# A change to a kernel

A Trainium2 kernel in raw Bass. Each change is traced through the code before it is run; then its result is given, and at the end why.

## The inputs

The reference program's inputs, by name, type and shape:

~~~text
x: float32 [16, 256, 512]
ctx_2048: float32 [16, 256, 512]
L0_attn_ln_gamma: float32 [512]
L0_attn_ln_beta: float32 [512]
L0_attn_W_in: float32 [1536, 512]
L0_attn_b_in: float32 [1536]
L0_attn_short_w: float32 [1536, 3]
L0_attn_short_b: float32 [1536]
L0_attn_k: float32 [512, 1024]
L0_attn_conv_bias: float32 [512]
L0_attn_W_out: float32 [512, 512]
L0_attn_b_out: float32 [512]
L0_xattn_ssm_kernel: float32 [32, 512]
L0_xattn_D: float32 [32]
L0_ffn_w1: float32 [2048, 512]
L0_ffn_w2: float32 [512, 2048]
~~~

## The kernel

This version passes the check below. Parts that the changes do not touch are left out, as marked.

~~~python
from contextlib import ExitStack
import concourse.bass as bass
from concourse import mybir
ALU = mybir.AluOpType
ACT = mybir.ActivationFunctionType
AX_X = mybir.AxisListType.X
F32 = mybir.dt.float32
F16 = mybir.dt.float16
BF16 = mybir.dt.bfloat16
U32 = mybir.dt.uint32
P = 128
T, B, D = 16, 256, 512
DC = D // P
E = 3 * D
EC = E // P
F = 2048
FC = F // P
TAPS = 3
WRAP = 2 * T
G8 = P // T
GROUPS = D // G8
HALF = B // P
QUAD = 4
NQ = T // QUAD
H, HD, L = 32, 8, 512
# ... lines 26 to 31 stand in the diff
TINY = 1e-30
HALF_ONE = 1536.0
LOW_HALF = 12582912.0 + 0x6600
def view(ap, offset, *dims):
    return bass.AP(ap.tensor, ap.offset + offset, [ap.ap[0], *[list(d) for d in dims]])
UNROLL = 4
def hyena_block(nc, w, early, dram):
# ... lines 39 to 41 left out
    X1, V, X0 = range(3)
# ... lines 43 to 48 left out
    PARTS = 4
    with ExitStack() as ctx:
        def sb(name, shape, dt=F32):
            return ctx.enter_context(nc.sbuf_tensor(name, shape, dt))
        def ps(name, shape, dt=F32):
            return ctx.enter_context(nc.psum_tensor(name, shape, dt))
        def sem(name):
            return ctx.enter_context(nc.semaphore(name))
        x_quad = sb("x_quad", [P, 2, QUAD, D])
# ... lines 58 to 62 left out
        conv_all = sb("conv_all", [P, 3, T, P])
        conv = [conv_all[:, n, :, :] for n in range(3)]
        v_tok = sb("v_tok", [P, P * T])
        v_ct = sb("v_ct", [P, T, P])
        y = sb("y", [P, DC, T, P])
        res, res_stored = early["res"], early["res_stored"]
# ... lines 69 to 78 left out
        ones = sb("ones", [P, P])
        sums = sb("sums", [P, 2, PARTS])
        total = sb("total", [P, 2])
        rms = sb("rms", [P, 2])
        wout_raw = view(v_tok[:, :], 0, (D, DC), (1, D))
        vectors = view(w["block_diag"][:, :, :], T * (DC - 1) * P, (D, 4), (1, D))
        gamma_bc, beta_bc = vectors[:, 0, :], vectors[:, 1, :]
        product = [vectors[:, 2, :], vectors[:, 3, :]]
# ... lines 87 to 99 stand in the diff
        x_rstd0 = sem("x_rstd0")
        x_rstd = sem("x_rstd")
        x_normed = sem("x_normed")
        x_turned = sem("x_turned")
# ... lines 104 to 111 left out
        vx_done = sem("vx_done")
        v_stored = sem("v_stored")
        v_loaded = sem("v_loaded")
        c_stored = sem("c_stored")
        c_loaded = sem("c_loaded")
        ch_full = sem("ch_full")
        ch_copied = sem("ch_copied")
        y_done = sem("y_done")
# ... lines 120 to 134 left out
        consts_made = sem("consts_made")
# ... lines 136 to 138 left out
        ssm_stored = sem("ssm_stored")
# ... lines 140 to 149 left out
        w_hi_done = sem("w_hi_done")
# ... lines 151 to 156 stand in the diff
        summed = sem("summed")
        mean_made = sem("mean_made")
        rms_made = sem("rms_made")
# ... lines 160 to 174 stand in the diff
        SCALE_AT = {2: 1, 7: 2, 12: 3}
        WOUT_AT = 2
        def raw_w_in(e):
            return view(x_quad[:, :, :, :], e * D, (1, D)) if e < 2 * QUAD else res[:, e - 2 * QUAD, :]
        FIRST_TURNS = KINDS + DC * NQ + DC + KINDS
# ... lines 180 to 203 left out
        with nc.Block() as block:
            @block.sync
            def _(sp):
# ... lines 207 to 212 left out
                def load_res(R):
                    hf, t = divmod(R, T)
                    if R >= 4:
                        sp.wait_ge(res_stored[R % 4], 16 * (R // 4))
                    sp.dma_start(res[:, R % 4, :], dram["x"][t, b_rows(hf), :]).then_inc(res_loaded[R % 4], 16)
# ... lines 218 to 221 left out
                def regroup(hf, cc):
                    ck = hf * DC + cc
                    vs = dram["v_scratch"]
                    half = T // 2
                    for pr in range(2):
                        if pr == 0 and ck >= 2:
                            sp.wait_ge(v_loaded, 16 * (ck - 1))
                        sp.wait_ge(vx_done, 2 * ck + pr + 1)
                        sp.dma_start(bass.AP(vs.tensor, (ck % 2) * P * T * P + (T - 1 - pr * half) * P, [[T * P, P], [-P, half], [1, P]]),
                                     conv[V][:, pr * half:(pr + 1) * half, :]).then_inc(v_stored, 16)
                    sp.wait_ge(v_stored, 2 * 16 * (ck + 1))
                    if ck >= 1:
                        sp.wait_ge(ch_full, chain_counts(hf, cc))
                    sp.dma_start(v_ct[:, :, :], bass.AP(vs.tensor, (ck % 2) * P * T * P, [[P, P], [G8 * T * P, T], [1, P]])).then_inc(v_loaded, 16)
                def bring_back(hf, cc):
                    cs = dram["c_scratch"]
                    k = hf * DC + cc
                    if k >= 1:
                        sp.wait_ge(c_loaded, 16 * k)
                    sp.wait_ge(ch_copied, 4 * (hf * DC + cc + 1))
                    sp.dma_start(bass.AP(cs.tensor, 0, [[P, P], [G8 * T * P, T], [1, P]]),
                                 v_tok[:, :].rearrange("p (g b) -> p g b", b=P)).then_inc(c_stored, 16)
                    if hf == 0:
                        sp.wait_ge(x_turned, DC * NQ)
                    else:
# ... lines 247 to 271 stand in the diff
                        sp.dma_start(raw_w_in(KINDS * cc + k), dram["W_in"][e * P:(e + 1) * P, :]).then_inc(win_loaded[cc], 16)
                load_w_in(0)
                for src, tile in ((dram["ln_beta"], beta_bc), (dram["ln_gamma"], gamma_bc)):
                    sp.dma_start(tile, bass.AP(src.tensor, 0, [[0, P], [1, D]])).then_inc(gb_loaded, 16)
# ... lines 276 to 312 left out
                load_quad(NQ + 1)
                sp.wait_ge(bd_zeroed, 2)
                fill_blocks(T * (DC - 1), T)
                bring_back(0, 1)
                regroup(0, 2)
# ... lines 318 to 349 stand in the diff
                    hf, q = divmod(Q, NQ)
                    if q == 0:
                        pe.wait_ge(ch_copied, 4 * hf * DC - 3 + dc)
# ... lines 353 to 399 left out
                            last = nc.tensor.matmul(turn_bank[(first + k) % 4][:, i, :], w["block_diag"][:, T * cc + j, :], v_ct[:, j, :],
                                                    start=True, stop=True)
# ... lines 402 to 419 left out
                def turn_w_in(cc):
                    for k in range(KINDS):
# ... lines 422 to 425 left out
                        elif cc >= 2 and k == 0:
                            pe.wait_ge(ch_copied, 4 * (cc - 1))
                        for dc in range(DC):
                            last = nc.tensor.transpose(w_bank(e)[:, dc, :], raw_w_in(e)[:, dc * P:(dc + 1) * P], w["ident"][:, :])
                        last.then_inc(w_turned, 1)
                def turn_w_out():
                    pe.wait_ge(wout_loaded, 16)
                    for j in range(DC):
                        pe.wait_ge(*turn_read(KINDS + DC * NQ + j - 4))
# ... lines 435 to 458 stand in the diff
                turn_quad(1)
                for hf in range(HALF):
                    for s in range(NSLOT):
                        slot(hf, s)
                        if hf == 0:
# ... lines 464 to 466 left out
                            if s == WOUT_AT:
# ... lines 468 to 473 stand in the diff
                                others = [(w_lo_done, KINDS * (cc + 2))] + [(wout_done, DC)] * (cc == 0)
                            elif hf > 0 and cc == 0:
                                quad = NQ * (hf + 1) - 1
                            if hf == 0 and cc == 0:
# ... lines 478 to 499 stand in the diff
                    q = Q % NQ
                    for dc in range(DC):
                        n = DC * Q + dc
                        act.wait_ge(x_turned, n + 1)
                        nc.scalar.copy(x_hi[:, dc, q * 512:(q + 1) * 512], x_bank(n)[:, :, :].rearrange("p t b -> p (t b)")).then_inc(x_hi_done, 1)
                def slot(hf, s):
# ... lines 506 to 509 left out
                    src = slot_bank[n % 2][:, :, :].rearrange("p q n -> p (q n)")
# ... lines 511 to 537 left out
                def scale_w_in(i):
                    act.wait_ge(unscales, i + 1)
                    for e in range(i * KINDS, (i + 1) * KINDS):
                        nc.scalar.activation(raw_w_in(e), raw_w_in(e), ACT.Copy, scale=row_inv[:, e:e + 1]).then_inc(win_scaled, 1)
                def copy_w_in(i):
                    for e in range(i * KINDS, (i + 1) * KINDS):
                        act.wait_ge(w_turned, e + 1)
                        nc.scalar.copy(w["w_hi"][:, :, e * P:(e + 1) * P], w_bank(e)[:, :, :]).then_inc(w_hi_done, 1)
                def copy_w_out():
                    for j in range(DC):
# ... lines 548 to 564 stand in the diff
                        bank = turn_bank[2 * (i % 2) + hh][:, :, :].rearrange("p a b -> p (a b)").bitcast(F16)
                        if i < PARTS:
                            out = view(w["w1_t"], (4 * i + 2 * hh) * P, (P, 2), (F, DC), (1, P))
# ... lines 568 to 574 stand in the diff
                split_hi(1)
                for hf in range(HALF):
                    for s in range(NSLOT):
                        slot(hf, s)
                        if hf == 0:
# ... lines 580 to 586 left out
                            if s in TURN_AT:
# ... lines 588 to 608 stand in the diff
            def _(dve):
# ... lines 610 to 694 left out
                    link(nc.vector.tensor_tensor(w["bias"][:, part], w["bias"][:, part], b_in_col[:, part], ALU.add))
# ... lines 696 to 698 left out
                def split_w_lo(i):
                    for e in range(i * KINDS, (i + 1) * KINDS):
                        dve.wait_ge(w_hi_done, e + 1)
                        nc.vector.tensor_tensor(w["w_lo"][:, :, e * P:(e + 1) * P], w_bank(e)[:, :, :],
                                                w["w_hi"][:, :, e * P:(e + 1) * P], ALU.subtract).then_inc(w_lo_done, 1)
                def long_kernels():
# ... lines 705 to 707 left out
                    link(nc.vector.tensor_copy(k_circle[:, :, T - 1:WRAP - 1], k_raw[:, :, 0:T]))
# ... lines 709 to 731 stand in the diff
                measure_w_in(0)
# ... lines 733 to 742 left out
                for hf in range(HALF):
                    more = hf + 1 < HALF
                    nxt = NQ * (hf + 1)
                    for s in range(NSLOT):
# ... lines 747 to 761 left out
                        elif s in (20, 21):
                            make_y(hf, s // 2 - 8, range(2 * (s % 2), 2 * (s % 2) + 2))
                        if more and s in QUAD_STATS_AT:
# ... lines 765 to 771 stand in the diff
                            norm_quad_stats(nxt + LATE_STATS_AT[t])
                        elif more and t in LATE_NORM_AT:
                            norm_quad(nxt + LATE_NORM_AT[t])
# ... lines 775 to 793 stand in the diff
                    pool.wait_ge(x_agg, QUAD * (Q + 1))
                    nc.gpsimd.tensor_scalar(rstd[:, Q, :], meanvar[:, Q, :, 1], EPS, None, ALU.add).then_inc(x_rstd0, 1)
                    pool.wait_ge(x_rstd0, Q + 1)
                    nc.gpsimd.tensor_tensor(rstd[:, Q, :], rstd[:, Q, :], w["neg_half"][:, 0:QUAD], ALU.pow).then_inc(x_rstd, 1)
                def res_rstd_of(R):
                    i = R % 2
                    pool.wait_ge(res_agg, R + 1)
# ... lines 801 to 804 left out
                    nc.gpsimd.tensor_tensor(r_rstd[:, i:i + 1], r_rstd[:, i:i + 1], w["neg_half"][:, 0:1], ALU.pow).then_inc(res_rstd, 1)
                def gamma_times(i):
                    for e in range(i * KINDS, (i + 1) * KINDS):
                        pool.wait_ge(beta_summed, e + 1)
                        nc.gpsimd.tensor_tensor(raw_w_in(e), raw_w_in(e), gamma_bc, ALU.mult).then_inc(times_gamma, 1)
                nc.gpsimd.memset(w["ident"][:, :], 0.0).then_inc(ident_made, 1)
                pool.wait_ge(ident_made, 1)
                nc.gpsimd.affine_select(out=w["ident"][:, :], in_=w["ident"][:, :], compare_op=ALU.not_equal, fill=1.0,
# ... lines 813 to 825 stand in the diff
                for i in range(1, DC):
                    gamma_times(i)
                pool.wait_ge(times_gamma, EC)
                nc.gpsimd.memset(w["block_diag"][:, T * (DC - 1):, :], 0.0).then_inc(bd_zeroed, 1)
                for hf in range(HALF):
                    more = hf + 1 < HALF
                    nxt = NQ * (hf + 1)
# ... lines 833 to 846 stand in the diff
        self.buf = c % 2
    def back(self, d):
        return Head(self.c - d, self.r)
    def exists(self):
        return self.r is not None or 0 <= self.c < H
    def count(self, per, j):
        v = per * self.c + j
        assert v >= 0
        return v if self.r is None else self.r * (UNROLL * per) + v
    def loads(self):
        v = 16 * (self.c // 2 + 1)
        return v if self.r is None else self.r * (8 * UNROLL) + v
    def index(self, engine):
        return self.c if self.r is None else engine.snap(self.r * UNROLL + self.c)
# ... lines 861 to 866 stand in the diff
def copy_twice(nc, out, bank):
    return nc.scalar.copy(out.rearrange("p n (r i) -> p n r i", r=2), view(bank, 0, (HD, LB * T), (0, 2), (1, HD)))
def near_pairs(nc, k, kx, kv):
    W2 = 2 * HD
    return nc.vector.tensor_tensor(view(kv, 0, (PAIRS, LB * T), (HD, 4), (1, HD)), view(k, 0, (HD, LB * T), (0, 4), (1, HD)),
                                   view(kx, 0, (W2, LB * T), (1, 4), (1, HD)), ALU.mult)
def far_pairs(nc, k, kx, kv):
# ... lines 874 to 880 stand in the diff
            return ctx.enter_context(nc.sbuf_tensor(name, shape, dt))
        def ps(name, shape, dt=F32):
            return ctx.enter_context(nc.psum_tensor(name, shape, dt))
        def sem(name):
# ... lines 885 to 891 stand in the diff
        z_up = sb("z_up", [P, 2, T, 4 * PLANE])
        z_dn = sb("z_dn", [P, 2, T, 4, HD])
# ... lines 894 to 919 left out
        o = sb("o", [P, 2, D])
        o_stats = sb("o_stats", [P, 6])
        o_mv = sb("o_mv", [P, 2])
        o_rstd = sb("o_rstd", [P, 1])
# ... lines 924 to 942 stand in the diff
        up2_done = sem("up2_done")
# ... lines 944 to 984 left out
        with nc.Block() as block:
            @block.sync
            def _(sp):
# ... lines 988 to 994 left out
                def load_x1(head):
                    start = load("x1_scratch", x1_tok, head, x1_loaded)
                    if head.c >= 2:
                        sp.wait_ge(x1_turned, head.back(2).count(1, 1))
                    start()
                def load_toep(head):
                    src = toeplitz(dram, head.index(sp))
# ... lines 1002 to 1008 left out
                def store(head):
                    dst = rows("out", head, sp)
                    sp.wait_ge(o_done, head.count(1, 1))
# ... lines 1012 to 1019 stand in the diff
                        load_x1(n.back(-2))
# ... lines 1021 to 1030 left out
            def _(pe):
                def turn_ctx(head):
# ... lines 1033 to 1035 left out
                    for lb in range(LB):
                        last = nc.tensor.transpose(ctx_bank[:, lb * P:(lb + 1) * P], ctx_rev[:, head.buf, lb * P:(lb + 1) * P], w["ident"][:, :])
                    last.then_inc(ctx_turned, 1)
                def turn_x1(head):
                    pe.wait_ge(x1_loaded[head.buf], head.loads())
                    if head.c >= 2:
                        pe.wait_ge(a_steps, head.back(2).count(3, 1))
                    elif head.c == 1:
                        pe.wait_ge(qx_done, 1)
                    for lb in range(LB):
# ... lines 1046 to 1051 stand in the diff
                            pe.wait_ge(kv_done, head.count(1, 1))
                        if tb >= 2:
                            pe.wait_ge(z_done, head.count(4, tb - 1))
                        elif head.c >= 1:
                            pe.wait_ge(z_done, head.back(1).count(4, tb + 3))
                    for sb_ in blocks:
                        for hh in range(2):
                            last = nc.tensor.matmul(view(conv_bank[tb % 2][:, hh, :], 0, (ROW64, T // 2), (1, PAIRS)),
# ... lines 1060 to 1071 left out
                        last = nc.tensor.transpose(back_bank[:, lb * P:(lb + 1) * P], att[:, head.buf, lb, :], w["ident"][:, :])
# ... lines 1073 to 1082 left out
                        last = nc.tensor.transpose(out[:, i * P:(i + 1) * P], hq_low[:, fc * P:(fc + 1) * P], w["ident16"][:, :])
# ... lines 1084 to 1098 left out
                        last = nc.tensor.transpose(out[:, dc * P:(dc + 1) * P], xq_low[:, dc * P:(dc + 1) * P], w["ident16"][:, :])
                    last.then_inc(xq_turned, 1)
                def ffn1(head, k):
# ... lines 1102 to 1113 left out
                    for dc in range(DC):
                        last = nc.tensor.matmul(bank[:, :], xq_t[:, dc, :], w["w1_t"][:, dc, k * 512:(k + 1) * 512],
                                                start=(dc == 0), stop=(dc == DC - 1))
# ... lines 1117 to 1122 stand in the diff
                        ffn1(h2, 0)
# ... lines 1124 to 1128 left out
                    if h2.exists():
                        ffn1(h2, 2)
# ... lines 1131 to 1138 stand in the diff
                        turn_back(h1)
# ... lines 1140 to 1308 left out
                    nc.vector.tensor_scalar(x_unscale[:, head.buf:head.buf + 1], x_step[:, :], w["inv_rms"][:, 0:1], None, ALU.mult).then_inc(xq_steps, 1)
# ... lines 1310 to 1319 left out
                    nc.vector.tensor_scalar(h_unscale[:, head.buf:head.buf + 1], h_step[:, :], w["inv_rms"][:, 1:2], None, ALU.mult).then_inc(hq_steps, 1)
# ... lines 1321 to 1405 left out
                    nc.gpsimd.tensor_tensor(a_rstd[:, :], a_rstd[:, :], w["neg_half"][:, 0:1], ALU.pow).then_inc(a_rstd1, 1)
# ... lines 1407 to 1415 left out
                    nc.gpsimd.tensor_tensor(o_rstd[:, :], o_rstd[:, :], w["neg_half"][:, 0:1], ALU.pow).then_inc(o_rstd1, 1)
# ... lines 1417 to 1434 left out
def build(nc, dram):
    with ExitStack() as ctx:
        def sb(name, shape, dt=F32):
# ... lines 1438 to 1444 stand in the diff
        w["w1_t"] = w["x_hi"][:, :, :]
        w["w2_t"] = w["x_lo"][:, :, :].rearrange("p c (k e) -> p (c k) e", e=D)
        early = {name: view(w["block_diag"][:, :, :], n * 2 * L, *dims) for n, (name, dims) in enumerate((
            ("ctx_tok", ((L, 2), (1, L))),
            ("ctx_rev", ((L, 2), (1, L))),
            ("toep", ((L, 2), (1, L))),
# ... lines 1451 to 1460 stand in the diff
            def sb_first(name, shape, dt=F32):
                return first.enter_context(nc.sbuf_tensor(name, shape, dt))
            w.update({
                "w_hi": sb_first("w_hi", [P, DC, E], F16), "w_lo": sb_first("w_lo", [P, DC, E], F16),
# ... lines 1465 to 1476 left out
def kernel(**inputs):
# ... lines 1478 to 1482 left out
    arrays, dram = {}, {}
    for name, short in _INPUTS.items():
        a = _np.ascontiguousarray(inputs[name])
        arrays[f"in_{short}"] = a
        dram[short] = nc.dram_tensor(f"in_{short}", a.shape, _mybir.dt.from_np(a.dtype), kind="ExternalInput").ap()
    dram["out"] = nc.dram_tensor("out_0", (T, B, D), F32, kind="ExternalOutput").ap()
    dram["k_scratch"] = nc.dram_tensor("k_scratch", (D, WRAP), F32).ap()
    dram["ssm_scratch"] = nc.dram_tensor("ssm_scratch", (H, TOEP), F32).ap()
    dram["c_scratch"] = nc.dram_tensor("c_scratch", (P, T, P), F32).ap()
    dram["v_scratch"] = nc.dram_tensor("v_scratch", (2, P, T, P), F32).ap()
    dram["x1_scratch"] = nc.dram_tensor("x1_scratch", (T, B, D), F32).ap()
# ... lines 1494 to 1496 left out
~~~

## The check

Each version is built for the chip and then run in the instruction-level simulator with its race detector on. The run must end, and the outputs must be finite and agree with the reference within bounds. A version can fail by a data race, a semaphore race, a deadlock, NaN or inf, wrong values, a read of memory that it has not written, or a refusal by the build. The simulator fills memory that was never written with NaN and refuses most reads of bytes that still belong to an earlier tile.

## Change 1, to the kernel above

~~~diff
--- before.py
+++ after.py
@@ -26,6 +26,7 @@
 LB = L // P
 PAIRS = 36
 TOEP = P + L
+ROW64 = 64
 EPS = 1e-5
 ROUND = 12582912.0
 QMAX = 127.0
@@ -87,13 +88,12 @@
         ssm_pad = view(conv_all[0:H, :, :, :], 2 * T * P, (1, TOEP))
         k_raw = view(conv_all[:, :, :, :], 2 * T * P + TOEP, (WRAP, DC), (1, WRAP))
         k_circle = view(conv_all[:, :, :, :], 2 * T * P + TOEP + DC * WRAP, (WRAP, DC), (1, WRAP))
-        part_raw = [view(x_quad[:, :, :, :], 0, (1, F)), view(x_quad[:, :, :, :], F, (1, F)),
-                    *[view(w[name][:, :, :].bitcast(F32), 0, (1, F)) for name in ("w_hi", "w_lo")], view(u[:, :, :], 0, (1, F)),
-                    *[view(conv_all[:, :, :, :], n * F, (1, F)) for n in range(3)]]
-        part_q = [view(v_ct[:, :, :].bitcast(F16), n * F, (1, F)) for n in range(2)]
-        squares = v_tok[:, :]
+        part_raw = [*[view(x_quad[:, :, :, :], n * F, (1, F)) for n in range(2)],
+                    *[view(conv_all[:, :, :, :], n * F, (1, F)) for n in (X1, V)],
+                    *[view(w[name][:, :, :].bitcast(F32), 0, (1, F)) for name in ("w_hi", "w_lo")],
+                    view(u[:, :, :], 0, (1, F)), view(conv_all[:, :, :, :], X0 * F, (1, F))]
+        turn_bank = [view(early["conv_bank"][i // 2][:, i % 2, :], 0, (P, 4), (1, P)) for i in range(4)]
         slot_bank = [ps(f"slot_bank{i}", [P, 2, 512]) for i in range(2)]
-        turn_bank = [ps(f"turn_bank{i}", [P, 4, P]) for i in range(4)]
         x_loaded = [sem(f"x_loaded{i}") for i in range(HALF * NQ)]
         x_stats = sem("x_stats")
         x_agg = sem("x_agg")
@@ -151,6 +151,7 @@
         w_lo_done = sem("w_lo_done")
         wout_done = sem("wout_done")
         taps_ready = sem("taps_ready")
+        stat_loaded = [sem(f"stat_loaded{i}") for i in range(2)]
         part_loaded = [sem(f"part_loaded{i}") for i in range(2 * PARTS)]
         squared = sem("squared")
         total_made = sem("total_made")
@@ -160,15 +161,16 @@
         inv_made = sem("inv_made")
         clipped = sem("clipped")
         rounded = sem("rounded")
-        ternary = sem("ternary")
         part_turned = sem("part_turned")
         part_done = sem("part_done")
         def quad_buf(Q):
             return y[:, Q, :, :].rearrange("p t b -> p (t b)").rearrange("p (t d) -> p t d", d=D) if Q < NQ else x_quad[:, Q % 2, :, :]
-        TOTAL_AT = {3: 0, 5: 1}
-        RMS_AT = {4: 0, 6: 1}
-        ROUND_AT = {5 + i: i for i in range(2 * PARTS)}
-        PART_AT = {7 + i: i for i in range(2 * PARTS)}
+        SQUARE_AT = {1: 0, 3: 1, 5: 2, 8: 3, 10: 4, 12: 5, 15: 6, 17: 7}
+        TOTAL_AT, SUM_MATRIX_AT, MEAN_AT, INVERSE_AT = 18, 19, 20, 21
+        ROUND_AT = {21: 0, 23: 1}
+        CLIP_AT = {i - 1: i for i in range(2, 2 * PARTS)}
+        PART_AT = {1 + i: i for i in range(2 * PARTS)}
+        CTX_AT, PAIRS_AT = 11, 12
         TURN_AT = {3: 1, 10: 2, 14: 3}
         SUM_AT = {0: 1, 5: 2, 10: 3}
         MEASURE_AT = {1: 1, 6: 2, 11: 3}
@@ -247,25 +249,32 @@
                         sp.wait_ge(out_full, T)
                     sp.wait_ge(c_stored, 16 * (k + 1))
                     sp.dma_start(y[:, cc, :, :], cs).then_inc(c_loaded, 16)
+                def part_source(i):
+                    if i < PARTS:
+                        return dram["w1"].rearrange("(q n p) d -> p q n d", p=P, q=PARTS)[:, i, :, :]
+                    return dram["w2"][(i - PARTS) * P:(i - PARTS + 1) * P, :]
+                def part_target(i, tile):
+                    return tile.rearrange("p (n d) -> p n d", d=D) if i < PARTS else tile
+                def load_stat(i):
+                    if i < 2:
+                        sp.wait_ge(x_turned, DC * (HALF * NQ - 1 + i))
+                    else:
+                        sp.wait_ge(squared, i - 1)
+                    sp.dma_start(part_target(i, part_raw[i % 2]), part_source(i)).then_inc(stat_loaded[i % 2], 16)
                 def load_part(i):
                     if i < 2:
-                        sp.wait_ge(x_turned, DC * (HALF * NQ - 1 + i))
+                        sp.wait_ge(squared, 2 * PARTS - 1 + i)
                     elif i == 2:
+                        sp.wait_ge(vx_done, 2 * HALF * DC)
+                    elif i == 3:
+                        sp.wait_ge(v_stored, 2 * 16 * HALF * DC)
+                    elif i == 4:
                         sp.wait_ge(slot_full, HALF * NSLOT)
-                    elif i == 4:
+                    elif i == 6:
                         sp.wait_ge(conv_done, HALF * NSLOT)
-                    elif i == 5:
-                        sp.wait_ge(vx_done, 2 * HALF * DC)
-                    elif i == 6:
-                        sp.wait_ge(v_stored, 2 * 16 * HALF * DC)
                     elif i == 7:
                         sp.wait_ge(y_done, 4 * HALF * DC)
-                    if i < PARTS:
-                        src = dram["w1"].rearrange("(q n p) d -> p q n d", p=P, q=PARTS)[:, i, :, :]
-                        dst = part_raw[i].rearrange("p (n d) -> p n d", d=D)
-                    else:
-                        src, dst = dram["w2"][(i - PARTS) * P:(i - PARTS + 1) * P, :], part_raw[i]
-                    sp.dma_start(dst, src).then_inc(part_loaded[i], 16)
+                    sp.dma_start(part_target(i, part_raw[i]), part_source(i)).then_inc(part_loaded[i], 16)
                 def load_w_in(cc):
                     for k in range(KINDS):
                         e = k * DC + cc
@@ -318,32 +327,52 @@
                 sp.wait_ge(w_turned, EC)
                 load_res(0)
                 load_res(1)
+                load_res(2)
                 bring_back(0, 2)
                 regroup(0, 3)
                 bring_back(0, 3)
                 for hf in range(HALF):
                     if hf + 1 == HALF:
+                        load_stat(0)
+                        load_stat(1)
+                        regroup(hf, 0)
+                        load_stat(2)
+                        load_stat(3)
+                        load_stat(4)
+                        bring_back(hf, 0)
+                        load_stat(5)
+                        regroup(hf, 1)
+                        load_stat(6)
+                        load_stat(7)
+                        bring_back(hf, 1)
+                        regroup(hf, 2)
                         load_part(0)
                         load_part(1)
-                        for cc in range(DC):
-                            regroup(hf, cc)
-                            bring_back(hf, cc)
-                        for i in range(2, 2 * PARTS - 1):
+                        bring_back(hf, 2)
+                        regroup(hf, 3)
+                        load_part(2)
+                        load_part(3)
+                        bring_back(hf, 3)
+                        for i in range(4, 2 * PARTS - 1):
                             load_part(i)
+                        sp.wait_ge(ch_full, 4 * HALF * DC)
+                        sp.wait_ge(ssm_stored, 16)
+                        for i in range(4):
+                            sp.wait_ge(res_stored[i], 16 * (T // 4))
+                        for h in range(2):
+                            heads = slice(h * HD, (h + 1) * HD)
+                            sp.dma_start(early["ctx_tok"][:, h, :], dram["ctx"][:, heads, :]).then_inc(early["ctx_loaded"][h], 16)
+                            sp.dma_start(early["toep"][:, h, :], toeplitz(dram, h)).then_inc(early["toep_loaded"][h], 16)
+                            sp.dma_start(early["x1_tok"][:, h, :], dram["x1_scratch"][:, heads, :]).then_inc(early["x1_loaded"][h], 16)
                     for t in range(T):
                         R = hf * T + t
-                        if R + 2 < HALF * T:
-                            load_res(R + 2)
+                        if R + 3 < HALF * T:
+                            load_res(R + 3)
                         store_res(R)
                         if hf + 1 < HALF and t in LOAD_QUAD_AT:
                             load_quad(NQ * (hf + 1) + LOAD_QUAD_AT[t])
                         if hf + 1 == HALF and t == 0:
                             load_part(2 * PARTS - 1)
-                            sp.wait_ge(ch_full, 4 * HALF * DC)
-                            sp.wait_ge(ssm_stored, 16)
-                            for h in range(2):
-                                sp.dma_start(early["ctx_tok"][:, h, :], dram["ctx"][:, h * HD:(h + 1) * HD, :]).then_inc(early["ctx_loaded"][h], 16)
-                                sp.dma_start(early["toep"][:, h, :], toeplitz(dram, h)).then_inc(early["toep_loaded"][h], 16)
             @block.tensor
             def _(pe):
                 def free_bank(Q, dc):
@@ -435,24 +464,39 @@
                         for dc in range(DC):
                             last = nc.tensor.transpose(wout_bank(j)[:, dc, :], wout_raw[:, j, dc * P:(dc + 1) * P], w["ident"][:, :])
                         last.then_inc(wout_turned, 1)
-                def sum_matrix(m):
-                    pe.wait_ge(total_made, m + 1)
-                    if m == 0:
-                        pe.wait_ge(consts_made, 2)
-                        pe.wait_ge(y_done, 4 * HALF * DC)
-                    nc.tensor.matmul(turn_bank[0][:, 0, m:m + 1], ones[:, :], total[:, m:m + 1], start=True, stop=True).then_inc(summed, 1)
+                def sum_matrix():
+                    pe.wait_ge(total_made, 1)
+                    pe.wait_ge(consts_made, 2)
+                    pe.wait_ge(ch_copied, 4 * (HALF * DC - 1))
+                    nc.tensor.matmul(turn_bank[0][:, 0, 0:2], ones[:, :], total[:, :], start=True, stop=True).then_inc(summed, 1)
                 def turn_part(i):
-                    pe.wait_ge(ternary, i + 1)
+                    pe.wait_ge(clipped, i + 1)
+                    low = view(part_raw[i].bitcast(F16), 0, (2, F))
                     for hh in range(2):
                         if i >= 2:
                             pe.wait_ge(part_done, 2 * (i - 2) + hh + 1)
-                        if i == 0 and hh == 0:
-                            pe.wait_ge(mean_made, 2)
+                        elif hh == 0:
+                            pe.wait_ge(ch_copied, 4 * HALF * DC)
                         out = turn_bank[2 * (i % 2) + hh][:, :, :].rearrange("p a b -> p (a b)").bitcast(F16)
                         for j in range(FC // 2):
-                            src = part_q[i % 2][:, (hh * FC // 2 + j) * P:(hh * FC // 2 + j + 1) * P]
-                            last = nc.tensor.transpose(out[:, j * P:(j + 1) * P], src, w["ident16"][:, :])
+                            fc = hh * FC // 2 + j
+                            last = nc.tensor.transpose(out[:, j * P:(j + 1) * P], low[:, fc * P:(fc + 1) * P], w["ident16"][:, :])
                         last.then_inc(part_turned, 1)
+                def turn_first_ctx():
+                    pe.wait_ge(early["ctx_reversed"], 1)
+                    pe.wait_ge(part_done, 2 * (2 * PARTS - 2) + 1)
+                    for lb in range(LB):
+                        last = nc.tensor.transpose(turn_bank[0][:, lb, :], early["ctx_rev"][:, 0, lb * P:(lb + 1) * P], w["ident"][:, :])
+                    last.then_inc(early["ctx_turned"], 1)
+                def convolve_first(tb):
+                    if tb == 0:
+                        pe.wait_ge(early["toep_loaded"][0], 16)
+                        pe.wait_ge(early["kv_done"], 1)
+                        pe.wait_ge(part_done, 2 * 2 * PARTS)
+                    for sb_ in range(tb + 1):
+                        for hh in range(2):
+                            last = first_conv(nc, early, turn_bank[2 * tb + hh][:, :, :].rearrange("p a b -> p (a b)"), tb, sb_, hh)
+                    last.then_inc(early["conv_full"], 1)
                 pe.wait_ge(ident_made, 2)
                 turn_w_in(0)
                 turn_quad(0)
@@ -468,6 +512,8 @@
                                 turn_w_out()
                             if s in TURN_AT:
                                 turn_w_in(TURN_AT[s])
+                        if hf + 1 == HALF and s == SUM_MATRIX_AT:
+                            sum_matrix()
                         for cc in pieces_after(s):
                             others, quad = (), None
                             if hf == 0 and cc < DC - 1:
@@ -478,22 +524,21 @@
                                 pe.wait_ge(bd_filled, 16 * G8)
                             if hf == 0 and cc == DC - 1:
                                 pe.wait_ge(bd_filled, 2 * 16 * G8)
+                            elif cc == DC - 1:
+                                pe.wait_ge(mean_made, 1)
                             convolve(hf, cc, others, quad)
                     for t in range(PARTIAL):
                         out_part(hf * T + t, range(DC - 1))
                     for t in range(T):
                         out_part(hf * T + t, range(DC) if t >= PARTIAL else [DC - 1])
-                        if hf + 1 == HALF and t in RMS_AT:
-                            sum_matrix(RMS_AT[t])
                         if hf + 1 == HALF and t in PART_AT:
                             turn_part(PART_AT[t])
+                        if hf + 1 == HALF and t == CTX_AT:
+                            turn_first_ctx()
                         if hf + 1 < HALF and t in QUAD_AT:
                             turn_quad(NQ * (hf + 1) + QUAD_AT[t])
-                pe.wait_ge(early["ctx_reversed"], 1)
-                pe.wait_ge(part_done, 2 * (2 * PARTS - 2) + 1)
-                for lb in range(L // P):
-                    last = nc.tensor.transpose(turn_bank[0][:, lb, :], early["ctx_rev"][:, 0, lb * P:(lb + 1) * P], w["ident"][:, :])
-                last.then_inc(early["ctx_turned"], 1)
+                for tb in range(2):
+                    convolve_first(tb)
             @block.scalar
             def _(act):
                 def split_hi(Q):
@@ -548,17 +593,15 @@
                         act.wait_ge(wout_turned, j + 1)
                         nc.scalar.copy(w["wout_t"][:, :, j * P:(j + 1) * P], wout_bank(j)[:, :, :]).then_inc(wout_done, 1)
                 def square(i):
+                    act.wait_ge(stat_loaded[i % 2], 16 * (i // 2 + 1))
+                    nc.scalar.activation(part_raw[i % 2], part_raw[i % 2], ACT.Square,
+                                         accum_out=sums[:, i // PARTS, i % PARTS:i % PARTS + 1]).then_inc(squared, 1)
+                def round_part(i):
                     act.wait_ge(part_loaded[i], 16)
                     if i == 0:
-                        act.wait_ge(c_stored, 16 * HALF * DC)
-                    else:
-                        act.wait_ge(squared, i)
-                    nc.scalar.activation(squares, part_raw[i], ACT.Square, accum_out=sums[:, i // PARTS, i % PARTS:i % PARTS + 1]).then_inc(squared, 1)
-                def make_ternary(i):
-                    act.wait_ge(rounded, i + 1)
-                    if i >= 2:
-                        act.wait_ge(part_turned, 2 * (i - 1))
-                    nc.scalar.activation(part_q[i % 2], part_raw[i], ACT.Identity, bias=w["minus_round"][:, 0:1]).then_inc(ternary, 1)
+                        act.wait_ge(rms_made, 1)
+                    m = i // PARTS
+                    nc.scalar.activation(part_raw[i], part_raw[i], ACT.Copy, scale=rms[:, m:m + 1], bias=LOW_HALF).then_inc(rounded, 1)
                 def copy_part(i):
                     for hh in range(2):
                         act.wait_ge(part_turned, 2 * i + hh + 1)
@@ -568,7 +611,7 @@
                         else:
                             out = view(w["w2_t"], hh * (FC // 2) * D + (i - PARTS) * P, (D, FC // 2), (1, P))
                         src = view(bank, 0, (DC * P, 2), (P, DC), (1, P)) if i < PARTS else view(bank, 0, (P, FC // 2), (1, P))
-                        nc.scalar.copy(out, src).then_inc(part_done, 1)
+                        nc.scalar.activation(out, src, ACT.Copy, bias=-HALF_ONE).then_inc(part_done, 1)
                 scale_w_in(0)
                 copy_w_in(0)
                 split_hi(0)
@@ -588,21 +631,20 @@
                                 copy_w_in(TURN_AT[s])
                         for cc in pieces_after(s):
                             copy_conv(hf, cc)
+                        if hf + 1 == HALF and s in SQUARE_AT:
+                            square(SQUARE_AT[s])
+                        if hf + 1 == HALF and s in ROUND_AT:
+                            round_part(ROUND_AT[s])
                     if hf + 1 < HALF:
                         for q in range(NQ):
                             split_hi(NQ * (hf + 1) + q)
                 for i in range(2 * PARTS):
-                    square(i)
-                act.wait_ge(consts_made, 3)
-                make_ternary(0)
-                for i in range(2 * PARTS):
-                    if i + 1 < 2 * PARTS:
-                        make_ternary(i + 1)
+                    if i + 2 < 2 * PARTS:
+                        round_part(i + 2)
                     copy_part(i)
-                    if i == PARTS - 1:
-                        for h in range(2):
-                            act.wait_ge(early["ctx_loaded"][h], 16)
-                            reverse_blocks(nc, early, h).then_inc(early["ctx_reversed"], 1)
+                for h in range(2):
+                    act.wait_ge(early["ctx_loaded"][h], 16)
+                    reverse_blocks(nc, early, h).then_inc(early["ctx_reversed"], 1)
                 act.wait_ge(early["ctx_turned"], 1)
                 copy_twice(nc, early["kx"], turn_bank[0][:, :, :].rearrange("p a b -> p (a b)")).then_inc(early["kx_done"], 1)
             @block.vector
@@ -709,23 +751,23 @@
                     nc.vector.tensor_tensor(k_circle[:, :, T - 1], k_circle[:, :, T - 1], conv_bias_col[:, :], ALU.add).then_inc(k_ready, 1)
                     dve.wait_ge(ssm_loaded, 32)
                     nc.vector.tensor_tensor(ssm_pad[:, P:P + 1], ssm_pad[:, P:P + 1], ssm_d_col[:, :], ALU.add).then_inc(ssm_ready, 1)
-                def total_of(m):
-                    dve.wait_ge(squared, PARTS * (m + 1))
-                    nc.vector.tensor_reduce(total[:, m:m + 1], sums[:, m, :], AX_X, ALU.add).then_inc(total_made, 1)
-                def mean_of(m):
-                    dve.wait_ge(summed, m + 1)
-                    nc.vector.tensor_scalar(rms[:, m:m + 1], turn_bank[0][:, 0, m:m + 1], 1.0 / (F * D), EPS, ALU.mult, ALU.max).then_inc(mean_made, 1)
-                    dve.wait_ge(rms_made, m + 1)
-                    nc.vector.reciprocal(w["inv_rms"][:, m:m + 1], rms[:, m:m + 1]).then_inc(inv_made, 1)
-                def round_part(i):
-                    m = i // PARTS
-                    if i % PARTS == 0:
-                        dve.wait_ge(rms_made, m + 1)
-                    dve.wait_ge(part_loaded[i], 16)
-                    dve.wait_ge(squared, i + 1)
-                    nc.vector.tensor_scalar(part_raw[i], part_raw[i], rms[:, m:m + 1], 1.0, ALU.mult, ALU.min).then_inc(clipped, 1)
-                    dve.wait_ge(clipped, i + 1)
-                    nc.vector.tensor_scalar(part_raw[i], part_raw[i], -1.0, ROUND, ALU.max, ALU.add).then_inc(rounded, 1)
+                def total_of():
+                    dve.wait_ge(squared, 2 * PARTS)
+                    nc.vector.tensor_reduce(total[:, :], sums[:, :, :], AX_X, ALU.add).then_inc(total_made, 1)
+                def mean_of():
+                    dve.wait_ge(summed, 1)
+                    nc.vector.tensor_scalar(rms[:, :], turn_bank[0][:, 0, 0:2], 1.0 / (F * D), EPS, ALU.mult, ALU.max).then_inc(mean_made, 1)
+                def inverse_of():
+                    dve.wait_ge(rms_made, 1)
+                    nc.vector.reciprocal(w["inv_rms"][:, :], rms[:, :]).then_inc(inv_made, 1)
+                def clip_part(i):
+                    dve.wait_ge(rounded, i + 1)
+                    nc.vector.tensor_scalar(part_raw[i], part_raw[i], LOW_HALF - 1.0, LOW_HALF + 1.0, ALU.max, ALU.min).then_inc(clipped, 1)
+                def first_pairs():
+                    dve.wait_ge(early["kx_done"], 1)
+                    turned = turn_bank[0][:, :, :].rearrange("p a b -> p (a b)")
+                    far_pairs(nc, turned, early["kx"], early["kv"])
+                    near_pairs(nc, turned, early["kx"], early["kv"]).then_inc(early["kv_done"], 1)
                 nc.vector.memset(u[:, 0:TAPS - 1, :], 0.0).then_inc(u_zeroed, 1)
                 sum_beta(0)
                 norm_quad_stats(0)
@@ -765,7 +807,17 @@
                             norm_quad_stats(nxt + QUAD_STATS_AT[s])
                         if more and s in QUAD_NORM_AT:
                             norm_quad(nxt + QUAD_NORM_AT[s])
+                        if not more and s == TOTAL_AT:
+                            total_of()
+                        if not more and s == MEAN_AT:
+                            mean_of()
+                        if not more and s == INVERSE_AT:
+                            inverse_of()
+                        if not more and s == 22:
+                            clip_part(0)
                     make_y(hf, DC - 1, range(4))
+                    if not more:
+                        clip_part(1)
                     for t in range(T):
                         R = hf * T + t
                         if more and t in LATE_STATS_AT:
@@ -775,19 +827,13 @@
                         res_stat(R)
                         if t >= 1:
                             res_norm(R - 1)
-                        if not more and t in TOTAL_AT:
-                            total_of(TOTAL_AT[t])
-                        if not more and t in RMS_AT:
-                            mean_of(RMS_AT[t])
-                        if not more and t in ROUND_AT:
-                            round_part(ROUND_AT[t])
+                        if not more and t in CLIP_AT:
+                            clip_part(CLIP_AT[t])
+                        if not more and t == PAIRS_AT:
+                            first_pairs()
                         if more and t in QUAD_AT:
                             split_lo(nxt + QUAD_AT[t])
                     res_norm(hf * T + T - 1)
-                dve.wait_ge(early["kx_done"], 1)
-                turned = turn_bank[0][:, :, :].rearrange("p a b -> p (a b)")
-                far_pairs(nc, turned, early["kx"], early["kv"])
-                near_pairs(nc, turned, early["kx"], early["kv"]).then_inc(early["kv_done"], 1)
             @block.gpsimd
             def _(pool):
                 def quad_rstd(Q):
@@ -813,13 +859,12 @@
                                         base=0, pattern=[[-1, P]], channel_multiplier=1).then_inc(ident_made, 1)
                 nc.gpsimd.memset(w["neg_half"][:, :], -0.5).then_inc(consts_made, 1)
                 nc.gpsimd.memset(ones[:, :], 1.0).then_inc(consts_made, 1)
-                nc.gpsimd.memset(w["minus_round"][:, :], -ROUND).then_inc(consts_made, 1)
                 nc.gpsimd.memset(ssm_pad[:, 0:P], 0.0).then_inc(pads_made, 1)
                 nc.gpsimd.memset(k_circle[:, :, WRAP - 1:WRAP], 0.0).then_inc(pads_made, 1)
                 pool.wait_ge(ident_made, 2)
                 nc.gpsimd.tensor_copy(w["ident16"][:, :], w["ident"][:, :]).then_inc(ident_made, 1)
                 gamma_times(0)
-                pool.wait_ge(consts_made, 3)
+                pool.wait_ge(consts_made, 2)
                 for Q in range(NQ):
                     quad_rstd(Q)
                 nc.gpsimd.memset(w["block_diag"][:, 0:T * (DC - 1), :], 0.0).then_inc(bd_zeroed, 1)
@@ -833,14 +878,13 @@
                     if more:
                         quad_rstd(nxt)
                         quad_rstd(nxt + 1)
+                    else:
+                        pool.wait_ge(mean_made, 1)
+                        nc.gpsimd.tensor_tensor(rms[:, :], rms[:, :], w["neg_half"][:, 0:2], ALU.pow).then_inc(rms_made, 1)
                     for t in range(T):
                         if more and t in LATE_STATS_AT:
                             quad_rstd(nxt + LATE_STATS_AT[t])
                         res_rstd_of(hf * T + t)
-                        if not more and t in RMS_AT:
-                            m = RMS_AT[t]
-                            pool.wait_ge(mean_made, m + 1)
-                            nc.gpsimd.tensor_tensor(rms[:, m:m + 1], rms[:, m:m + 1], w["neg_half"][:, 0:1], ALU.pow).then_inc(rms_made, 1)
 class Head:
     def __init__(self, c, r=None):
         self.c, self.r = c, r
@@ -861,6 +905,10 @@
 def toeplitz(dram, h):
     src = dram["ssm_scratch"]
     return bass.AP(src.tensor, h * TOEP + 1, [[1, P], [1, L]])
+def first_conv(nc, early, bank, tb, sb_, hh):
+    half = T // 2
+    return nc.tensor.matmul(view(bank, 0, (ROW64, half), (1, PAIRS)), early["toep"][:, 0, (tb - sb_) * P:(tb - sb_ + 1) * P],
+                            early["kv"][:, sb_ * T + hh * half:sb_ * T + (hh + 1) * half, :], start=(sb_ == 0), stop=(sb_ == tb))
 def reverse_blocks(nc, early, buf):
     ctx, rev = (early[name][:, buf, :].rearrange("p (n l) -> p n l", l=P) for name in ("ctx_tok", "ctx_rev"))
     return nc.scalar.copy(rev, ctx[:, :, ::-1])
@@ -874,7 +922,6 @@
     return nc.vector.tensor_tensor(view(kv, 4 * HD, (PAIRS, LB * T), (1, 4)), view(k, 0, (HD, LB * T), (1, 4)),
                                    view(kx, 4, (2 * HD, LB * T), (1, 4)), ALU.mult)
 def heads_block(nc, w, early, dram):
-    ROW64 = 64
     PLANE = 12
     with ExitStack() as ctx:
         def sb(name, shape, dt=F32):
@@ -885,7 +932,7 @@
             return ctx.enter_context(nc.semaphore(name))
         ctx_tok, toep, kx = early["ctx_tok"], early["toep"], early["kx"]
         ctx_rev = early["ctx_rev"]
-        x1_tok = sb("x1_tok", [P, 2, L])
+        x1_tok = early["x1_tok"]
         x1_res = sb("x1_res", [P, 2, L])
         qx = sb("qx", [P, 2, LB * T, 2 * HD])
         kv = [early["kv"], sb("kv", [P, LB * T, PAIRS])[:, :, :]]
@@ -924,19 +971,19 @@
         o_shift = sb("o_shift", [P, 1])
         xq_low = view(xq_f[:, :].bitcast(F16), 0, (2, D))
         hq_low = view(hq_f[:, :].bitcast(F16), 0, (2, F))
-        conv_bank = [ps(f"conv_bank{i}", [P, 2, 512]) for i in range(2)]
+        conv_bank = early["conv_bank"]
         back_bank = ps("back_bank", [P, 512])
         ctx_bank = ps("ctx_bank", [P, 512])
         hq_bank = ps("hq_bank", [P, 512])
         ff_bank = ps("ff_bank", [P, 512])
         ctx_loaded, toep_loaded = early["ctx_loaded"], early["toep_loaded"]
-        x1_loaded = [sem(f"x1_loaded{i}") for i in range(2)]
+        x1_loaded = early["x1_loaded"]
         x1r_loaded = [sem(f"x1r_loaded{i}") for i in range(2)]
         stored = [sem(f"stored{i}") for i in range(2)]
         ctx_reversed, ctx_turned, kx_done, kv_done = (early[name] for name in ("ctx_reversed", "ctx_turned", "kx_done", "kv_done"))
         x1_turned = sem("x1_turned")
         qx_done = sem("qx_done")
-        conv_full = sem("conv_full")
+        conv_full = early["conv_full"]
         z_zeroed = sem("z_zeroed")
         eps_made = sem("eps_made")
         z_done = sem("z_done")
@@ -1012,8 +1059,6 @@
                     sp.dma_start(dst, o[:, head.buf, :]).then_inc(stored[head.buf], 16)
                 for i in range(4):
                     sp.wait_ge(early["res_stored"][i], 16 * (HALF * T // 4))
-                load_x1(Head(0))
-                load_x1(Head(1))
                 def body(n):
                     if n.back(-2).exists():
                         load_ctx(n.back(-2))
@@ -1046,6 +1091,8 @@
                         last = nc.tensor.transpose(back_bank[:, lb * P:(lb + 1) * P], x1_tok[:, head.buf, lb * P:(lb + 1) * P], w["ident"][:, :])
                     last.then_inc(x1_turned, 1)
                 def convolve(head, tb, blocks):
+                    if head.c == 0 and tb < 2:
+                        return
                     if blocks[0] == 0:
                         if tb == 0:
                             pe.wait_ge(toep_loaded[head.buf], head.loads())
@@ -1117,6 +1164,8 @@
                     last.then_inc(ff1_full, 1)
                 def body(n):
                     h1, h2 = n.back(1), n.back(2)
+                    if n.c == 0:
+                        turn_x1(n)
                     if n.exists():
                         convolve(n, 0, [0])
                     if h2.exists():
@@ -1131,8 +1180,6 @@
                         ffn1(h2, 3)
                     if n.exists():
                         convolve(n, 1, [1])
-                    if n.c == 0:
-                        turn_x1(n)
                     if n.exists():
                         convolve(n, 2, [0])
                     if h1.exists():
@@ -1438,7 +1485,7 @@
             return ctx.enter_context(nc.sbuf_tensor(name, shape, dt))
         w = {
             "ident": sb("ident", [P, P]), "ident16": sb("ident16", [P, P], F16), "neg_half": sb("neg_half", [P, QUAD]),
-            "inv_rms": sb("inv_rms", [P, 2]), "minus_round": sb("minus_round", [P, 1]),
+            "inv_rms": sb("inv_rms", [P, 2]),
             "block_diag": sb("block_diag", [P, GROUPS, P]),
             "x_hi": sb("x_hi", [P, DC, T * P], F16), "x_lo": sb("x_lo", [P, DC, T * P], F16),
         }
@@ -1451,10 +1498,12 @@
             ("kx", ((2 * HD, LB * T), (1, 2 * HD))),
             ("kv", ((PAIRS, LB * T), (1, PAIRS))),
         ))}
-        for name in ("ctx_reversed", "ctx_turned", "kx_done", "kv_done"):
+        early["x1_tok"] = view(w["block_diag"][:, :, :], 4 * 2 * L + LB * T * PAIRS, (L, 2), (1, L))
+        for name in ("ctx_reversed", "ctx_turned", "kx_done", "kv_done", "conv_full"):
             early[name] = ctx.enter_context(nc.semaphore(name))
-        for name in ("ctx_loaded", "toep_loaded"):
+        for name in ("ctx_loaded", "toep_loaded", "x1_loaded"):
             early[name] = [ctx.enter_context(nc.semaphore(f"{name}{i}")) for i in range(2)]
+        early["conv_bank"] = [ctx.enter_context(nc.psum_tensor(f"conv_bank{i}", [P, 2, 512], F32)) for i in range(2)]
         early["res"] = sb("res", [P, 4, D])
         early["res_stored"] = [ctx.enter_context(nc.semaphore(f"res_stored{i}")) for i in range(4)]
         with ExitStack() as first:
~~~

### Trace

1. Inventory, in diff order.
- Constants: `ROW64` becomes global.
- `part_raw` is reordered: parts 2 and 3 sit in conv_all X1 and V, 4 and 5 in w_hi/w_lo, 6 in u, 7 in X0. `part_q` and `squares` go. `turn_bank` becomes views of `early["conv_bank"]`.
- Semaphores: `stat_loaded[2]` added, `ternary` removed. Schedule tables are new.
- sync: `load_stat`, new `load_part` waits, a third `load_res` ahead, early x1 loads.
- tensor: one `sum_matrix`, `turn_part` reading low halves, `turn_first_ctx` inside the loop, `convolve_first`.
- scalar: `square` in slots, `round_part`, `copy_part` with a bias.
- vector: `total_of`, `mean_of`, `inverse_of`, `clip_part`, `first_pairs`. gpsimd: one pow on [P,2], no `minus_round`.
- heads: `x1_tok`, `x1_loaded`, `conv_full`, `conv_bank` come from `early`; head 0 skips tb 0 and 1; `turn_x1` moves first.

2. Do the new early views fit? `block_diag` has 64*128 = 8192 elements per partition. ctx_tok, ctx_rev, toep and kx take 0..4095, kv takes 4096 + 64*36 = 6400. `x1_tok` starts at `4 * 2 * L + LB * T * PAIRS` = 6400 and ends at 7424. It overlaps gamma/beta and the last block-diagonal chunk, whose last readers are the (1,3) matmuls. `sp.wait_ge(ch_full, 4 * HALF * DC)` = 32 precedes the load and covers them.

3. Are the x1 rows already in DRAM? Heads 0 and 1 are batches 0..15, taken to belong to half 0 (`b_rows` is left out). The added `sp.wait_ge(res_stored[i], 16 * (T // 4))` asks 64, four stores per slot, R = 0..15. Stores 16 onward are issued later by the same queue, so 64 can only mean those four. Heads waits `head.loads()` = 16 on `x1_loaded`, one early DMA each. The counts agree.

4. Look-ahead of three in four res slots. R=1 loads 4 into slot 0 and waits res_stored[0] >= 16; store 0 was issued one trip before. R=15 loads 18 into slot 2, waits 64, stores 2, 6, 10, 14, all issued. R=16 loads 19, waits res_stored[3] >= 64, store 15. `load_res(2)` follows `w_turned` = EC, so its use as raw W_in is over.

5. `load_stat` and `square`. Load 0 waits x_turned 28 (Q=6 left buffer 0), load 1 waits 32. Load 2 waits squared >= 1, load 7 waits 6, so the square two before has finished with that buffer. `square(i)` waits 16*(i//2+1): 16, 16, 32, ..., 64. Load 2 cannot be issued before square 0 completes, so only one DMA per semaphore is in flight, which is what the Trainium skill's DMA page demands (two in flight can fill each other's count). `load_part(0)` waits 7, which is squares 0..6, and part 1 waits 8.

6. Can sync and scalar wait on each other? Square 2 at s=5 needs load 2, behind `regroup(1,0)`, which needs V and X1 of chunk 0. Square 5 at s=12 needs load 5, behind `bring_back(1,0)`, which wants ch_copied 20. `pieces_after` is left out, but half 0 bounds it: `turn_w_in(2)` at s=10 waits ch_copied 4 ahead of that slot's pieces, so piece 0 is at s<=9. `turn_w_in(3)` at s=14 waits 8, so piece 1 is at s<=13. Load 6 for s=15 sits behind `regroup(1,1)`, whose slots are past. Load 7 waits squared 6 (s=12) and serves s=17. No cycle appears in this stretch.

7. `sum_matrix` at s=19 stands before that slot's pieces and waits ch_copied >= 28, so piece 2 must be at s<=18. The printed lines say it is at or after 14 (w_lo_done 12) and `make_y(hf, 2)` begins at s=20. The placement inside 14..18 is likely, but the deciding line is left out. Its other input is total_made: vector s=18, after squares through s=17. Bank 0 is read by `mean_of`; `convolve(1,3)` waits `mean_made`, so no overwrite or bank collision follows.

8. The rms chain: vector s=20 mean, gpsimd pow after mean_made, `rms_made` 1, then scalar s=21 and `inverse_of`. gpsimd runs nothing of half 1 ahead of it. Vector s=20 needs c_loaded for chunk 2, whose sync entry follows `load_part(1)` at squared 8. Closed by square 7 at s=17.

9. Is the number trick exact? LOW_HALF = 12582912 + 26112 has bits 0x4B406600. Spacing there is 1, so the affine rounds to an integer. The clip bounds ±1 give low halves 0x65FF, 0x6600, 0x6601, which as fp16 are 1535, 1536, 1537. The copy adds -1536, giving -1, 0, 1. Clipping after rounding equals rounding after clipping here. The view `(2, F)` takes the low half. Scalar and immediate operands to ACTIVATE are allowed by the Trainium skill's ScalarE page.

10. Overwritten regions. Part 2 on X1 waits vx_done 16; part 3 on V waits v_stored 256 = 2*16*8; parts 4 and 5 follow slot_full; u follows conv_done; X0 follows y_done 32. x_hi/x_lo are written by `copy_part` only after part_turned, which follows all slot matmuls on the tensor queue, and the TensorE page states matmuls complete in order.

11. The tail loop. Clip i is at vector t=i-1, needs round i, which follows `copy_part(i-3)`, which needs `turn_part(i-3)` at tensor t=i-2. For i=3: vector t=2, tensor t=1. For i=7: vector t=6, tensor t=5, and part 7 is loaded after store 16, which needs only vector t=1. Turn 7 at t=8 follows clip 7. No wait points forward.

12. Banks at the end. `turn_first_ctx` at t=11 waits part_done 13, the copy of part 6's first half from bank 0. Scalar reads it, then vector under kx_done. `convolve_first` waits kv_done and part_done 16. turn_bank[2*tb+hh] is conv_bank[tb][:, hh]. Extent is 7*64+36 = 484 of 512, one bank. The lag l+p-127 with the reversed context gives a causal Toeplitz. PSUM remains 4+4 banks in both blocks.

13. Does the early return skip later heads? `head.c == 0` would be wrong for a register head with c=0. The former `if n.c == 0: turn_x1(n)` and `elif head.c == 1: pe.wait_ge(qx_done, 1)` treat small c as absolute heads, so loop heads start higher, though the loop itself is left out. conv_full is 2 before heads, matching count(4, 1) and count(4, 2). tb=2 still waits z_done 1.

14. Removed names: `minus_round` and consts_made 3 have no printed remaining user; inv_made drops to one increment with no printed waiter. Bitcast of sliced views keeps element alignment: offset 512 words becomes 1024 halves.

15. Weighing: no fault is established. The riskiest new access is the early x1 load over `block_diag`, closed by `sp.wait_ge(ch_full, 4 * HALF * DC)` together with the res_stored waits. The leftover doubt is the place of piece 2 against `sum_matrix` at s=19, which would be a hang. The forecast is that the version passes.

Verdict before the run: it passes the check (chance of passing: 77 in 100).

### Result

The version passed the check. It also gave the right result on a Trainium2 chip.

## Why change 1 passed

A near version read memory that it had not written, or went out of bounds:

~~~text
RuntimeError: Attempt to read data for psum tensor conv_bank0 (id: 7) accessed memory that's potentially conflicting with
  - turn_bank0 (line 55, 
~~~

From that version to this one:

~~~diff
--- before.py
+++ after.py
@@ -93,5 +93,5 @@
                     *[view(w[name][:, :, :].bitcast(F32), 0, (1, F)) for name in ("w_hi", "w_lo")],
                     view(u[:, :, :], 0, (1, F)), view(conv_all[:, :, :, :], X0 * F, (1, F))]
-        turn_bank = [ps(f"turn_bank{i}", [P, 4, P]) for i in range(4)]
+        turn_bank = [view(early["conv_bank"][i // 2][:, i % 2, :], 0, (P, 4), (1, P)) for i in range(4)]
         slot_bank = [ps(f"slot_bank{i}", [P, 2, 512]) for i in range(2)]
         x_loaded = [sem(f"x_loaded{i}") for i in range(HALF * NQ)]
@@ -972,5 +972,5 @@
         xq_low = view(xq_f[:, :].bitcast(F16), 0, (2, D))
         hq_low = view(hq_f[:, :].bitcast(F16), 0, (2, F))
-        conv_bank = [ps(f"conv_bank{i}", [P, 2, 512]) for i in range(2)]
+        conv_bank = early["conv_bank"]
         back_bank = ps("back_bank", [P, 512])
         ctx_bank = ps("ctx_bank", [P, 512])
@@ -1504,4 +1504,5 @@
         for name in ("ctx_loaded", "toep_loaded", "x1_loaded"):
             early[name] = [ctx.enter_context(nc.semaphore(f"{name}{i}")) for i in range(2)]
+        early["conv_bank"] = [ctx.enter_context(nc.psum_tensor(f"conv_bank{i}", [P, 2, 512], F32)) for i in range(2)]
         early["res"] = sb("res", [P, 4, D])
         early["res_stored"] = [ctx.enter_context(nc.semaphore(f"res_stored{i}")) for i in range(4)]
~~~

The easiest place to break was the hand-over of head 0's first two convolution results across the two blocks. `convolve_first` writes them through `turn_bank[2 * tb + hh]` in the first block. `convolve` then returns at once for `head.c == 0 and tb < 2`, so the heads block reads `conv_bank` without having written it.

This holds because `turn_bank` is now a view, `early["conv_bank"][i // 2][:, i % 2, :]`, and heads takes `conv_bank = early["conv_bank"]`. Both names reach the same two PSUM tensors, entered on `build`'s outer `ctx`, and these outlive both blocks. Index 2*tb+hh maps to tensor tb, half hh. Each result ends at element 7*64+36 = 484 of 512.

The near version made `turn_bank` and `conv_bank` as separate `ps(...)` tensors, one set per block. Its message names a read of `conv_bank0` whose bytes still belong to `turn_bank0`. That fits head 0's first read of a result written under the older name, though the message does not print the reading instruction, so the pair is likely.

The deciding rule is the simulator's, shown by the message: most reads may not take bytes that still belong to an earlier tensor. The overlap it reports suggests the banks coincided, so harm on a chip is doubtful; the near version was not run there.

The trace in hindsight. The forecast was right. Step 12 decided it: "turn_bank[2*tb+hh] is conv_bank[tb][:, hh]" is the identity that makes the skipped convolutions safe. It did not say that one tensor must own the bytes across both blocks, and step 15 ranked the `x1_tok` load riskiest instead.

Step 7 rested on the left-out `pieces_after`. Step 13 rested on the left-out loop and on unprinted `conv_full` waits, and step 3 guessed `b_rows`. The pass settles these doubts for the simulator, including piece 2 against `sum_matrix` at s=19, which did not hang. The correct chip result agrees.

To carry over. When a change moves the producing matmuls of a result into an earlier block and the reader stays in a later one, check that both use one PSUM tensor whose context encloses both blocks, and that the index mapping selects the same bank.
